# A change to a kernel

A Trainium2 kernel in raw Bass. Each change is traced through the code before it is run; then its result is given, and at the end why.

## The inputs

From the reference program:

~~~python
kernel_name = 'mk_adaln_ffn_d2_seqx_r4_3d198b'
~~~

The reference program's inputs, by name, type and shape:

~~~text
x: float32 [32, 64, 1024]
cond_128: float32 [32, 128]
fside_S_0: float32 [64]
L0_cond_W0: float32 [128, 128]
L0_cond_b0: float32 [128]
L0_cond_W1: float32 [128, 128]
L0_cond_b1: float32 [128]
L0_cond_W2: float32 [128, 8]
L0_cond_b2: float32 [8]
L0_cond_weight: float32 [8, 64, 64, 1]
L0_cond_bias_k: float32 [8, 64]
L0_ffn_weight: float32 [1024, 1024]
L0_ffn_bias: float32 [1024]
L0_ffn_gate_w: float32 [8, 1024]
L0_ffn_in_channel_scale: float32 [8, 1024]
L0_ffn_out_channel_scale: float32 [8, 1024]
L1_cond_weight: float32 [64, 16, 9]
L1_cond_c_weight: float32 [64, 128]
L1_ffn_W: float32 [1024, 1024]
L1_ffn_b: float32 [1024]
L1_ffn_Wq: float32 [256, 1024]
L1_ffn_Wk: float32 [256, 1024]
L1_ffn_A: float32 [8, 16, 1024]
L1_ffn_Bm: float32 [8, 1024, 16]
~~~

## The kernel

This version passes the check below. Parts that the changes do not touch are left out, as marked.

~~~python
from contextlib import ExitStack
import concourse.bass as bass
from concourse import mybir
F32 = mybir.dt.float32
F32R = mybir.dt.float32r
ALU = mybir.AluOpType
ACT = mybir.ActivationFunctionType
AX = mybir.AxisListType
P = 128
B, S, H = 32, 64, 1024
TILES = B * S // P
PAIRS = TILES // 2
L8 = H // P
HALF = 512
E = 8
K8 = 8
R = 16
DK = 32
GROUPS, CG, TAPS = 4, 16, 9
NBG = 2 * GROUPS
NB = P + 1
NQK = 2 * E * DK
NA = E * R
NW = NQK + NA + HALF
C_W0, C_W1, C_W2 = 0, 128, 256
# ... lines 26 to 31 stand in the diff
    x1_dram = nc.dram_tensor("x1_scratch", (TILES * P, H), F32, kind="Internal").ap()
    rows_dram = nc.dram_tensor("token_rows_scratch", (2, B, S), F32, kind="Internal").ap()
    aggb_row = rows_dram[0:1].rearrange("a b s -> a (b s)")
    ctx_row = rows_dram[1:2].rearrange("a b s -> a (b s)")
    ctx = ExitStack()
    with ctx:
        def sb(name, shape, dt=F32):
            return ctx.enter_context(nc.sbuf_tensor(name, shape, dt))
        def sem(name):
            return ctx.enter_context(nc.semaphore(name))
        def sems(name):
            return [sem(f"{name}{p}") for p in range(2)]
        cst = sb("cst", [P, C_END])
        rws = sb("rws", [64, R_END])
        late = sb("late", [P, 2 * L8 * HALF], F32R)
        early = sb("early", [P, 2, L8, NW], F32R)
        lora = sb("lora", [P, 2, H], F32R)
        band = sb("band", [P, 2, 2 * GROUPS, P], F32R)
        stage = sb("stage", [P, 2, NW])
        scale_w = sb("scale_w", [64, H], F32R)
        parts = sb("parts", [P, 2, 2, L8, P], F32R)
        work = sb("work", [P, 4, H])
        xs = sb("xs", [P, 2, H])
        shared = sb("shared", [P, 2 * NBG * NB])
        taps = sb("taps", [P, 2, NBG, NB], F32R)
        bias_bc = sb("bias_bc", [P, H])
        row_bc = sb("row_bc", [P, 2, P])
        routing = sb("routing", [P, 4, 4, E], F32R)
        routing_t = sb("routing_t", [64, P], F32R)
        gate = sb("gate", [P, 64])
        qk = sb("qk", [P, 2, NQK // 2])
        wh = sb("wh", [P, NA])
        wh_t = sb("wh_t", [P, 2, P], F32R)
        hid = sb("hid", [P, 2, B])
        att = sb("att", [B, 64])
        att_t = sb("att_t", [K8, B])
        tok_rows = sb("tok_rows", [B, 2, S])
        signs = late[:, :].rearrange("p (c n) -> p c n", c=L8)
        wlate_s = late[:, :].rearrange("p (a c n) -> p a c n", a=2, c=L8)
        y_t = work[:, 0, :].rearrange("p (c t) -> p c t", c=L8)
        os_sb = work[:, 1, :]
        resid = work[:, 2:4, :]
        mix_w = work[0:K8, :, :].rearrange("k a n -> k (a n)").rearrange("k (o i) -> k o i", o=S)
        agg = shared[:, 0:B * S]
        agg_bo = agg.rearrange("p (b o) -> p b o", b=B)
        raw = shared[:, :].rearrange("p (a n r) -> p a n r", a=2, n=NBG)
        ident = cst[:, C_ID:C_ID + P]
        bank = [ctx.enter_context(nc.psum_tensor(f"bank{k}", [P, HALF], F32)) for k in range(8)]
# ... lines 80 to 85 left out
        x_loaded = sems("x_loaded")
        aggb_loaded = sems("aggb_loaded")
        ctx_loaded = sems("ctx_loaded")
        stage_loaded = sems("stage_loaded")
        stage_hi = sems("stage_hi")
        stage_lo = sems("stage_lo")
# ... lines 92 to 101 left out
        agg_zeroed = sem("agg_zeroed")
        agg_done = sem("agg_done")
        agg_ready = sem("agg_ready")
# ... lines 105 to 107 left out
        y_done = sem("y_done")
        y_biased = sem("y_biased")
        logits_done = sem("logits_done")
# ... lines 111 to 118 left out
        routing_copied = sem("routing_copied")
        in_scale_done = sem("in_scale_done")
        out_scale_done = sem("out_scale_done")
        u_ready = sem("u_ready")
        u_hi = sem("u_hi")
        u_lo = sem("u_lo")
        ffn0_done = sem("ffn0_done")
        out_scale_ready = sem("out_scale_ready")
        scaled = sem("scaled")
        xb_ready = sem("xb_ready")
        x1_ready = sem("x1_ready")
        x1_stored = sems("x1_stored")
        pads_zeroed = sem("pads_zeroed")
        raw_loaded = sems("raw_loaded")
        taps_hi = sem("taps_hi")
        taps_lo = sem("taps_lo")
        conv_done = sem("conv_done")
        z_biased = sem("z_biased")
        z_hi = sem("z_hi")
        z_lo = sem("z_lo")
        qk_done = sem("qk_done")
# ... lines 140 to 142 left out
        score_max = sem("score_max")
        score_exp = sem("score_exp")
        score_rcp = sem("score_rcp")
        weights_ready = sem("weights_ready")
        lora_done = sem("lora_done")
        wh_ready = sem("wh_ready")
        wh_turned = sem("wh_turned")
# ... lines 150 to 155 stand in the diff
        out_stored = sems("out_stored")
        block = ctx.enter_context(nc.Block())
        def tile_rows(dram, t):
            return dram[bass.ds(t * P, P), :]
        @block.sync
        def _(sp):
            def load_x(i, p):
                sp.dma_start(xs[:, p, :], tile_rows(x, 2 * i + p)).then_inc(x_loaded[p], 16)
            def load_row(row, i, p, loaded):
                src = row[0:1, bass.ds((2 * i + p) * P, P)]
                sp.dma_start(row_bc[:, p, :], src.broadcast_to([P, P])).then_inc(loaded[p], 16)
            def load_stage(p, src, n):
                sp.dma_start(stage[:, p, 0:n], src).then_inc(stage_loaded[p], 16)
            sp.dma_start(cst[:, :], consts).then_inc(consts_loaded, 16)
# ... lines 170 to 174 left out
            for c in range(2):
                load_stage(c, wsign[:, c, :], H)
            sp.wait_ge(scale_ready, 1)
            sp.dma_start(bias_bc[:, :], bias0.broadcast_to([P, H])).then_inc(bias0_loaded, 16)
# ... lines 179 to 183 left out
            sp.wait_ge(stage_hi[0], 4)
            load_stage(0, wearly[:, 0, :], NW)
            sp.wait_ge(stage_hi[1], 4)
            load_stage(1, toep, H)
            def store_x1(i, p, both):
                sp.wait_ge(x1_ready, both)
                sp.dma_start(tile_rows(x1_dram, 2 * i + p), resid[:, p, :]).then_inc(x1_stored[p], 16)
            def step0(i, p):
                both = 4 * i + 2 * p + 2
                sp.wait_ge(xb_ready, both)
                sp.wait_ge(y_biased, both)
# ... lines 195 to 197 left out
            sp.wait_ge(stage_hi[1], 5)
            sp.wait_ge(stage_lo[1], 1)
            load_stage(1, bm, H)
            with sp.Fori(0, PAIRS - 1) as i:
                step0(i, 0)
                sp.wait_ge(stage_hi[0], i + 5)
                sp.wait_ge(stage_lo[0], i + 1)
                load_stage(0, wearly[:, bass.ds(i + 1, 1), :].rearrange("p a n -> p (a n)"), NW)
                step0(i, 1)
            last = PAIRS - 1
            for p in range(2):
                sp.wait_ge(y_biased, 4 * last + 2 * p + 2)
                load_row(ctx_row, 0, p, ctx_loaded)
            def load_raw(i, p):
                sp.wait_ge(x1_stored[p], 16 * (i + 1))
                src = tile_rows(x1_dram, 2 * i + p).rearrange("(n c) (l q) -> l c n q", c=CG, l=L8)
                half = L8 // 2
                for lo in range(2):
                    for l in range(half):
                        part = (lo * half + l) * CG
                        at = 1 - lo
                        sp.dma_start(raw[part:part + CG, p, :, at:at + P],
                                     src[(1 - lo) * half + l]).then_inc(raw_loaded[p], 16)
            sp.wait_ge(pads_zeroed, 2)
            load_raw(0, 0)
            load_raw(0, 1)
# ... lines 224 to 244 stand in the diff
            with sp.Fori(0, PAIRS - 1) as i:
                for p in range(2):
                    both = 4 * i + 2 * p + 2
                    sp.wait_ge(taps_lo, both)
                    sp.wait_ge(z_biased, both)
                    load_raw(i + 1, p)
                    load_row(ctx_row, i + 1, p, ctx_loaded)
                    store_out(i, p, both)
# ... lines 253 to 261 stand in the diff
            pe.wait_ge(consts_loaded, 16)
            mm(bank[0][:, 0:B], cst[:, C_W0:C_W0 + P], cst[:, C_CT:C_CT + B], start=True, stop=True).then_inc(mlp_done, 1)
            mm(bank[1][0:B, 0:S], cst[:, C_CT:C_CT + B], cst[:, C_CW:C_CW + S], start=True, stop=True).then_inc(ctx_done, 1)
            pe.wait_ge(mlp_act, 1)
            mm(bank[0][:, B:2 * B], cst[:, C_W1:C_W1 + P], hid[:, 0, :], start=True, stop=True).then_inc(mlp_done, 1)
            pe.wait_ge(mlp_act, 2)
            mm(bank[2][0:B, 0:K8], hid[:, 1, :], cst[:, C_W2:C_W2 + K8], start=True, stop=True).then_inc(mlp_done, 1)
            pe.wait_ge(att_step, 5)
            nc.tensor.transpose(bank[3][0:K8, 0:B], att[:, 32:32 + K8], ident[0:B, 0:B]).then_inc(att_turned, 1)
            pe.wait_ge(att_t_ready, 1)
            pe.wait_ge(rows_loaded, 16)
            mm(bank[0][0:B, 0:S], att_t[:, :], rws[0:K8, R_BK:R_BK + S], start=True, stop=True).then_inc(aggb_done, 1)
# ... lines 274 to 282 stand in the diff
                pe.wait_ge(x_loaded[p], 16 * (i + 1))
                for h in range(2):
                    for c in range(4):
# ... lines 286 to 349 stand in the diff
                period0(i, 0, i, 1)
# ... lines 351 to 405 stand in the diff
            pe.wait_ge(stage_lo[1], 2)
            pe.wait_ge(z_biased, 2)
# ... lines 408 to 434 stand in the diff
            for k in range(2):
                act.wait_ge(mlp_done, k + 1)
                do(hid[:, k, :], bank[0][:, k * B:(k + 1) * B], ACT.Gelu,
                   bias=cst[:, C_B0 + k:C_B0 + k + 1]).then_inc(mlp_act, 1)
            act.wait_ge(att_step, 2)
            do(att[:, 16:16 + K8], att[:, 0:K8], ACT.Exp, bias=att[:, 8:9], accum_out=att[:, 9:10]).then_inc(att_exp, 1)
            act.wait_ge(scales_loaded, 16)
            do(scale_w[:, :], bias_bc[0:64, :], ACT.Copy).then_inc(scale_hi, 1)
            def sign_chunk(c):
                p = c % 2
                act.wait_ge(stage_loaded[p], 16 * (c // 2 + 1))
                do(signs[:, c, :], stage[:, p, 0:H], ACT.Sign).then_inc(stage_hi[p], 1)
# ... lines 447 to 460 stand in the diff
                do(gate[:, 8:16], bank[2][:, 0:E], ACT.Exp, bias=gate[:, 0:1], accum_out=gate[:, 1:2]).then_inc(gate_exp, 1)
# ... lines 462 to 469 stand in the diff
            by_token = lambda a, h: a[:, :, 64 * h:64 * h + 64]
            def copy_out_scale(i, p, reused):
                for h in range(2):
                    act.wait_ge(out_scale_done, 4 * i + 2 * p + h + 1)
                    if reused:
                        act.wait_ge(x1_ready, 4 * i + 2 * p - 1 + h)
                    do(os_sb[:, h * HALF:(h + 1) * HALF], bank[6 + h][:, :], ACT.Copy).then_inc(out_scale_ready, 1)
            def round_stage(p, n, loaded, dst):
                act.wait_ge(stage_loaded[p], loaded)
                do(dst, stage[:, p, 0:n], ACT.Copy).then_inc(stage_hi[p], 1)
            def tile0(i, p, reused=True, fresh=False):
                gate_exps(i, p)
                copy_routing(i, p)
                if not fresh:
                    act.wait_ge(ffn0_done, 4 * i + 2 * p - 2)
                round_parts(i, p, u_ready, u_hi, by_block)
                copy_out_scale(i, p, reused)
            tile0(0, 0, False, True)
            round_stage(1, H, 16 * 5, band[:, 0, :, :].rearrange("p a n -> p (a n)"))
            tile0(0, 1, True, True)
            with act.Fori(0, PAIRS - 1) as i:
                round_stage(0, NW, (i + 5) * 16, early[:, 0, bass.ds(i, 1), :].rearrange("p a n -> p (a n)"))
                tile0(i + 1, 0)
                tile0(i + 1, 1)
            def round_taps(i, p, first=False):
                act.wait_ge(raw_loaded[p], (i + 1) * (16 * L8))
                if not first:
                    act.wait_ge(conv_done, 4 * i + 2 * p)
                do(taps[:, 0, :, :], raw[:, p, :, :], ACT.Copy).then_inc(taps_hi, 1)
            round_taps(0, 0, True)
            round_stage(0, NW, 16 * 12, early[:, 0, L8 - 1, :])
            round_stage(1, H, 16 * 6, lora[:, 0, :])
# ... lines 502 to 512 stand in the diff
                act.wait_ge(score_max, 4 * i + 2 * p + 2)
# ... lines 514 to 522 stand in the diff
                period1(i, 0, i, 1, i + 1)
                period1(i, 1, i + 1, 0, i + 1)
            last = PAIRS - 1
            period1(last, 0, last, 1, None)
            period1(last, 1, None, None, None)
        @block.vector
        def _(dve):
# ... lines 530 to 532 left out
            v.tensor_tensor(tok_rows[:, 1, :], bank[1][0:B, 0:S], rws[0:B, R_FS:R_FS + S], ALU.add).then_inc(tok_rows_ready, 1)
            dve.wait_ge(mlp_done, 3)
            v.tensor_tensor(att[:, 0:K8], bank[2][0:B, 0:K8], rws[0:B, R_B2:R_B2 + K8], ALU.add).then_inc(att_step, 1)
# ... lines 536 to 542 left out
            v.tensor_copy(att_t[:, :], bank[3][0:K8, 0:B]).then_inc(att_t_ready, 1)
            dve.wait_ge(aggb_done, 1)
            v.tensor_copy(tok_rows[:, 0, :], bank[0][0:B, 0:S]).then_inc(tok_rows_ready, 1)
            dve.wait_ge(scale_hi, 1)
            v.tensor_scalar(scale_w[:, :], scale_w[:, :].bitcast(F32), rws[:, R_SG:R_SG + 1], None,
                            ALU.mult).then_inc(scale_signed, 1)
            dve.wait_ge(scale_signed, 1)
            v.scalar_tensor_tensor(scale_w[:, :], bias_bc[0:64, :], rws[:, R_LO:R_LO + 1], scale_w[:, :].bitcast(F32),
                                   ALU.mult, ALU.add).then_inc(scale_ready, 1)
            v.memset(routing[:, 2:4, :, :].bitcast(F32), 0.0).then_inc(routing_zeroed, 1)
            dve.wait_ge(agg_zeroed, 1)
            for k in range(4):
# ... lines 555 to 566 stand in the diff
                t1 = 2 * i + p + 1
                dve.wait_ge(logits_done, t1)
                v.tensor_reduce(gate[:, 0:1], bank[2][:, 0:E], AX.X, ALU.max, negate=True).then_inc(gate_max, 1)
                dve.wait_ge(gate_exp, t1)
                v.reciprocal(gate[:, 4:5], gate[:, 1:2]).then_inc(gate_rcp, 1)
                dve.wait_ge(gate_rcp, t1)
                dve.wait_ge(routing_ready, t1 - 1)
                v.tensor_scalar(gate[:, 32:40], gate[:, 8:16], gate[:, 4:5], None, ALU.mult).then_inc(gate_prob, 1)
                dve.wait_ge(gate_prob, t1)
                prob = gate[:, 32:40].rearrange("p (a b e) -> p a b e", a=1, b=1).broadcast_to([P, 2, 2, E])
                v.tensor_copy(routing[:, 0:2, 0:2, :], prob).then_inc(routing_hi, 1)
                dve.wait_ge(routing_hi, t1)
                v.tensor_tensor(routing[:, 0:2, 2:4, :], prob, routing[:, 0:2, 0:2, :].bitcast(F32),
                                ALU.subtract).then_inc(routing_ready, 1)
            def scale_in(i, p):
                for h in range(2):
                    dve.wait_ge(in_scale_done, 4 * i + 2 * p + h + 1)
# ... lines 584 to 591 stand in the diff
            def scale_out(i, p, h):
                dve.wait_ge(ffn0_done, 4 * i + 2 * p + h + 1)
                dve.wait_ge(out_scale_ready, 4 * i + 2 * p + h + 1)
                o = os_sb[:, h * HALF:(h + 1) * HALF]
                v.tensor_tensor(o, bank[4 + h][:, :], o, ALU.mult).then_inc(scaled, 1)
            by_block = lambda a, h: a[:, 4 * h:4 * h + 4, :]
            by_token = lambda a, h: a[:, :, 64 * h:64 * h + 64]
            def period0(i, p, ni, q, last_y=False):
                add_mix_bias(ni, q)
# ... lines 601 to 603 left out
                route(ni, q)
                scale_out(i, p, 0)
                scale_in(ni, q)
                take_rest(ni, q, u_hi, u_lo, by_block)
                scale_out(i, p, 1)
            add_mix_bias(0, 0, True)
            route(0, 0)
            scale_in(0, 0)
            take_rest(0, 0, u_hi, u_lo, by_block)
            with dve.Fori(0, PAIRS - 1) as i:
                period0(i, 0, i, 1)
                period0(i, 1, i + 1, 0)
# ... lines 616 to 625 stand in the diff
                    v.tensor_tensor(zt, bank[h][:, :].rearrange("p (n l c) -> p n l c", n=4, l=L8),
                                    add.broadcast_to([P, 4, L8, CG]), ALU.add).then_inc(z_biased, 1)
            dve.wait_ge(u_lo, 2 * TILES)
# ... lines 629 to 634 stand in the diff
                v.tensor_tensor(qk[:, 1, :], bank[2][:, 0:NQK // 2], qk[:, 0, :], ALU.mult).then_inc(qk_mult, 1)
                dve.wait_ge(qk_mult, t1)
                v.tensor_reduce(gate[:, 24:32], qk[:, 1, :].rearrange("p (e d) -> p e d", e=E), AX.X,
                                ALU.add).then_inc(scores_ready, 1)
                dve.wait_ge(scores_ready, t1)
                v.tensor_reduce(gate[:, 5:6], gate[:, 24:32], AX.X, ALU.max, negate=True).then_inc(score_max, 1)
                dve.wait_ge(score_max, 2 * t1 - 1)
                v.tensor_scalar(gate[:, 2:3], gate[:, 5:6], float(DK) ** -0.5, None, ALU.mult).then_inc(score_max, 1)
                dve.wait_ge(score_exp, t1)
                v.reciprocal(gate[:, 6:7], gate[:, 3:4]).then_inc(score_rcp, 1)
                dve.wait_ge(score_rcp, t1)
                dve.wait_ge(lora_done, t1)
                w = gate[:, 16:24].rearrange("p (e a) -> p e a", a=1).broadcast_to([P, E, R])
                v.scalar_tensor_tensor(wh[:, :].rearrange("p (e r) -> p e r", e=E), w, gate[:, 6:7],
# ... lines 649 to 659 stand in the diff
                    o = resid[:, p, h * HALF:(h + 1) * HALF]
                    v.tensor_tensor(o, bank[4 + 2 * p + h][:, :], o, ALU.add).then_inc(out_ready, 1)
            with dve.Fori(0, PAIRS - 1) as i:
                period1(i, 0, i, 1)
                period1(i, 1, i + 1, 0)
            period1(last, 0, last, 1)
            period1(last, 1, None, None)
        @block.gpsimd
        def _(pool):
            g = nc.gpsimd
            g.memset(agg, 0.0).then_inc(agg_zeroed, 1)
            def add_bias0(i, p, first_tiles=False):
# ... lines 672 to 674 left out
                g.tensor_tensor(resid[:, p, :], xs[:, p, :], bias_bc[:, :], ALU.add).then_inc(xb_ready, 2)
            def make_x1(i, p):
                pool.wait_ge(xb_ready, 4 * i + 2 * p + 2)
                for h in range(2):
                    pool.wait_ge(scaled, 4 * i + 2 * p + h + 1)
                    cols = slice(h * HALF, (h + 1) * HALF)
                    g.tensor_tensor(resid[:, p, cols], os_sb[:, cols], resid[:, p, cols], ALU.add).then_inc(x1_ready, 1)
            def rest_of_stage(p, n, rounded, dst, hi):
                pool.wait_ge(stage_hi[p], rounded)
                g.tensor_tensor(dst, stage[:, p, 0:n], hi.bitcast(F32), ALU.subtract).then_inc(stage_lo[p], 1)
            pool.wait_ge(agg_done, 4)
# ... lines 686 to 688 left out
            rest_of_stage(1, H, 5, band[:, 1, :, :].rearrange("p a n -> p (a n)"),
                          band[:, 0, :, :].rearrange("p a n -> p (a n)"))
            with pool.Fori(0, PAIRS - 1) as i:
                make_x1(i, 0)
                chunk = [early[:, a, bass.ds(i, 1), :].rearrange("p a n -> p (a n)") for a in range(2)]
                rest_of_stage(0, NW, i + 5, chunk[1], chunk[0])
# ... lines 695 to 697 left out
            last = PAIRS - 1
            def rest_of_taps(i, p):
                pool.wait_ge(taps_hi, 2 * i + p + 1)
                g.tensor_tensor(taps[:, 1, :, :], raw[:, p, :, :], taps[:, 0, :, :].bitcast(F32),
                                ALU.subtract).then_inc(taps_lo, 2)
            make_x1(last, 0)
            rest_of_taps(0, 0)
            rest_of_stage(0, NW, 12, early[:, 1, L8 - 1, :], early[:, 0, L8 - 1, :])
# ... lines 706 to 714 stand in the diff
                g.tensor_tensor(resid[:, p, :], resid[:, p, :], bias_bc[:, :], ALU.add).then_inc(resid_ready, 1)
            with pool.Fori(0, PAIRS - 1) as i:
                for p in range(2):
                    add_bias1(i, p)
                    rest_of_taps(i + 1, p)
            add_bias1(last, 0)
            add_bias1(last, 1)
_INS = ["x", "consts", "rows", "mix", "wsign", "scales", "bias0", "toep", "wearly", "wlate", "bm", "bias1"]
def lay_out(a):
# ... lines 724 to 726 left out
    perm = lambda w, axis: np.moveaxis(np.moveaxis(w, axis, -1).reshape(*np.moveaxis(w, axis, -1).shape[:-1], P, L8)
                                       .swapaxes(-1, -2).reshape(np.moveaxis(w, axis, -1).shape), -1, axis)
    turned = lambda w: w.reshape(w.shape[0], P, L8).transpose(1, 2, 0)
# ... lines 730 to 733 left out
    consts[:, C_CW:C_CW + S] = f["L1_cond_c_weight"].T
    consts[:, C_CT:C_CT + B] = f["cond_128"].T
    consts[:, C_B0] = f["L0_cond_b0"]
    consts[:, C_B1] = f["L0_cond_b1"]
    consts[:, C_GATE:C_GATE + L8 * E] = turned(f["L0_ffn_gate_w"]).reshape(P, L8 * E)
    consts[:, C_ID:C_ID + P] = np.eye(P, dtype=np.float32)
    rows = z(64, R_END)
    rows[0:B, R_B2:R_B2 + K8] = f["L0_cond_b2"]
    rows[0:B, R_FS:R_FS + S] = f["fside_S_0"]
    rows[0:K8, R_BK:R_BK + S] = f["L0_cond_bias_k"]
    is_lo = (np.arange(64) // E) % 2
    rows[:, R_LO] = is_lo
    rows[:, R_SG] = 1 - 2 * is_lo
    mix = f["L0_cond_weight"].reshape(K8, S * S)
# ... lines 748 to 750 left out
    cw = f["L1_cond_weight"].reshape(GROUPS, CG, CG, TAPS)
    toep = z(2, L8, CG, GROUPS, L8, CG)
    for l in range(L8):
        for k in range(TAPS):
            m = l + k
            toep[m // L8, m % L8, :, :, l, :] = cw[:, :, :, k].transpose(2, 0, 1)
    toep = toep.transpose(1, 2, 0, 3, 4, 5).reshape(P, 2 * GROUPS * P)
    w1 = turned(perm(f["L1_ffn_W"], 0))
    wearly = np.concatenate([turned(f["L1_ffn_Wq"]), turned(f["L1_ffn_Wk"]),
                             turned(f["L1_ffn_A"].reshape(NA, H)), w1[:, :, 0:HALF]], axis=2)
    bm = perm(f["L1_ffn_Bm"], 1).transpose(0, 2, 1).reshape(NA, H)
    return dict(x=perm(f["x"], 2).reshape(TILES * P, H), consts=consts, rows=rows, mix=mix, wsign=wsign,
                scales=scales, bias0=perm(f["L0_ffn_bias"], 0)[None], toep=toep, wearly=wearly,
                wlate=w1[:, :, HALF:], bm=bm, bias1=perm(f["L1_ffn_b"], 0)[None])
def kernel(**inputs):
# ... lines 766 to 775 left out
    out = nc.dram_tensor("out_tokens", (TILES * P, H), F32, kind="ExternalOutput").ap()
# ... lines 777 to 779 left out
    return got.reshape(B, S, L8, P).swapaxes(2, 3).reshape(B, S, H)
~~~

## The check

Each version is built for the chip and then run in the instruction-level simulator with its race detector on. The run must end, and the outputs must be finite and agree with the reference within bounds. A version can fail by a data race, a semaphore race, a deadlock, NaN or inf, wrong values, a read of memory that it has not written, or a refusal by the build. The simulator fills memory that was never written with NaN and refuses most reads of bytes that still belong to an earlier tile.

## Change 1, to the kernel above

~~~diff
--- before.py
+++ after.py
@@ -26,6 +26,8 @@
 C_CW, C_CT, C_B0, C_B1 = 264, 328, 360, 361
 C_GATE, C_ID = 362, 426
 C_END = 554
+PRODUCTS = ((0, 0), (0, 1), (1, 0))
+LOGITS_AT, TURN_AT, CONV0_AT = 3, 23, 16
 R_B2, R_FS, R_BK, R_LO, R_SG = 0, 8, 72, 136, 137
 R_END = 138
 def adaln_ffn_kernel(nc, x, consts, rows, mix, wsign, scales, bias0, toep, wearly, wlate, bm, bias1, out):
@@ -150,6 +152,9 @@
         wh_hi = sem("wh_hi")
         wh_lo = sem("wh_lo")
         ffn1_done = sem("ffn1_done")
+        late_loaded = sems("late_loaded")
+        late_hi = sem("late_hi")
+        late_lo = sem("late_lo")
         resid_loaded = sems("resid_loaded")
         resid_ready = sem("resid_ready")
         out_ready = sem("out_ready")
@@ -224,21 +229,19 @@
             sp.wait_ge(xb_ready, 2 * TILES)
             sp.dma_start(bias_bc[:, :], bias1.broadcast_to([P, H])).then_inc(bias1_loaded, 16)
             store_x1(last, 0, 4 * last + 2)
+            pairs = wlate.rearrange("q (k c) n -> k q (c n)", c=2)
+            for k in range(2):
+                sp.dma_start(xs[:, k, :], pairs[k]).then_inc(late_loaded[k], 16)
             for p in range(2):
                 sp.wait_ge(stage_hi[p], (12, 6)[p])
                 sp.wait_ge(stage_lo[p], (8, 2)[p])
-                load_stage(p, wlate[:, p, :], HALF)
+                sp.dma_start(stage[:, p, 0:H], pairs[2 + p]).then_inc(late_loaded[p], 16)
             store_x1(last, 1, 4 * last + 4)
             def load_resid(i, p):
                 sp.dma_start(resid[:, p, :], tile_rows(x1_dram, 2 * i + p)).then_inc(resid_loaded[p], 16)
             for p in range(2):
                 sp.wait_ge(x1_stored[p], 16 * PAIRS)
                 load_resid(0, p)
-            for c in range(2, L8):
-                p = c % 2
-                sp.wait_ge(stage_hi[p], (12, 6)[p] + c // 2)
-                sp.wait_ge(stage_lo[p], (8, 2)[p] + c // 2)
-                load_stage(p, wlate[:, c, :], HALF)
             def store_out(i, p, both):
                 sp.wait_ge(out_ready, both)
                 sp.dma_start(tile_rows(out, 2 * i + p), resid[:, p, :]).then_inc(out_stored[p], 16)
@@ -253,9 +256,12 @@
                     sp.wait_ge(out_stored[p], 16 * (i + 1))
                     load_resid(i + 1, p)
             store_out(last, 0, 4 * last + 2)
-            store_out(last, 1, 4 * last + 4)
+            for h in range(2):
+                sp.wait_ge(out_ready, 4 * last + 3 + h)
+                cols = slice(h * HALF, (h + 1) * HALF)
+                sp.dma_start(tile_rows(out, TILES - 1)[:, cols], resid[:, 1, cols]).then_inc(out_stored[1], 16)
             for p in range(2):
-                sp.wait_ge(out_stored[p], 16 * PAIRS)
+                sp.wait_ge(out_stored[p], 16 * (PAIRS + p))
         @block.tensor
         def _(pe):
             mm = nc.tensor.matmul
@@ -274,9 +280,12 @@
             pe.wait_ge(mix_loaded, 16)
             for o in range(S):
                 k, at = 4 + o // 16, (o % 16) * B
-                for h in range(2):
-                    last = mm(bank[k][64 * h:64 * h + 64, at:at + B], mix_w[:, o, :], att_t[:, :],
+                if o < S - 1:
+                    last = mm(bank[k][:, at:at + B], mix_w[:, o:o + 2, :].rearrange("k o i -> k (o i)"), att_t[:, :],
                               start=True, stop=True)
+                else:
+                    mm(bank[k][0:64, at:at + B], mix_w[:, o, :], att_t[:, :], start=True, stop=True)
+                    last = mm(bank[k][64:128, at:at + B], mix_w[:, 0, :], att_t[:, :], start=True, stop=True)
                 if o % 16 == 15:
                     last.then_inc(agg_done, 1)
             def product_y(i, p):
@@ -286,64 +295,69 @@
                         at = (4 * h + c) * P
                         last = mm(bank[h][:, c * P:(c + 1) * P], xs[:, p, at:at + P],
                                   agg[:, bass.ds((2 * i + p) * P, P)], start=True, stop=True)
-                last.then_inc(y_done, 1)
-            def product_logits(i, p):
-                pe.wait_ge(y_biased, 4 * i + 2 * p + 2)
-                for c in range(L8):
-                    last = mm(bank[2][:, 0:E], y_t[:, c, :], cst[:, C_GATE + c * E:C_GATE + (c + 1) * E],
-                              start=(c == 0), stop=(c == L8 - 1))
-                last.then_inc(logits_done, 1)
-            def product_scales(i, p):
+                    last.then_inc(y_done, 1)
+            def logits_step(i, p, c):
+                if c % 4 == 0:
+                    pe.wait_ge(y_biased, 4 * i + 2 * p + 1 + c // 4)
+                last = mm(bank[2][:, 0:E], y_t[:, c, :], cst[:, C_GATE + c * E:C_GATE + (c + 1) * E],
+                          start=(c == 0), stop=(c == L8 - 1), skip_group_check=True)
+                if c == L8 - 1:
+                    last.then_inc(logits_done, 1)
+            def turn_routing(i, p):
                 pe.wait_ge(routing_ready, 2 * i + p + 1)
                 nc.tensor.transpose(bank[3][:, 0:P], routing[:, :, :, :].bitcast(F32).rearrange("p a b e -> p (a b e)"),
                                     ident).then_inc(routing_turned, 1)
-                pe.wait_ge(routing_copied, 2 * i + p + 1)
-                for h in range(2):
-                    for c in range(4):
-                        at = (4 * h + c) * P
-                        last = mm(bank[2 + h][:, c * P:(c + 1) * P], scale_w[0:32, at:at + P], routing_t[0:32, :],
-                                  start=True, stop=True)
+            def in_scale_step(i, p, c):
+                if c == 0:
+                    pe.wait_ge(routing_copied, 2 * i + p + 1)
+                last = mm(bank[2 + c // 4][:, c % 4 * P:(c % 4 + 1) * P], scale_w[0:32, c * P:(c + 1) * P],
+                          routing_t[0:32, :], start=True, stop=True, skip_group_check=True)
+                if c % 4 == 3:
                     last.then_inc(in_scale_done, 1)
+            def product_out_scale():
                 for h in range(2):
                     mm(bank[6 + h][:, :], routing_t[32:64, :], scale_w[32:64, h * HALF:(h + 1) * HALF],
                        start=True, stop=True).then_inc(out_scale_done, 1)
-            def product_ffn0(p, h, blocks):
-                for c in blocks:
-                    for a in range(2):
-                        last = mm(bank[4 + h][:, :], parts[:, p, a, c, :], signs[:, c, h * HALF:(h + 1) * HALF],
-                                  start=(c == 0 and a == 0), stop=(c == L8 - 1 and a == 1))
-                if blocks[-1] == L8 - 1:
+            def ffn0_step(i, p, k, first_tile=False):
+                h, c, a = k // 16, k % 16 // 2, k % 2
+                if k in (0, 8):
+                    pe.wait_ge(u_hi, 4 * i + 2 * p + 1 + k // 8)
+                    pe.wait_ge(u_lo, 4 * i + 2 * p + 1 + k // 8)
+                if k % 16 == 0 and not first_tile:
+                    pe.wait_ge(scaled, 4 * i + 2 * p - 1 + h)
+                if first_tile and h == 0 and a == 0:
+                    pe.wait_ge(stage_hi[c % 2], c // 2 + 1)
+                last = mm(bank[4 + h][:, :], parts[:, p, a, c, :], signs[:, c, h * HALF:(h + 1) * HALF],
+                          start=(k % 16 == 0), stop=(k % 16 == 15), skip_group_check=True)
+                if k % 16 == 15:
                     last.then_inc(ffn0_done, 1)
-            first, second = range(L8 // 2), range(L8 // 2, L8)
-            def ffn0_a(i, p, first_tile=False):
-                pe.wait_ge(u_hi, 4 * i + 2 * p + 2)
-                pe.wait_ge(u_lo, 4 * i + 2 * p + 2)
-                if not first_tile:
-                    pe.wait_ge(scaled, 4 * i + 2 * p - 1)
-                product_ffn0(p, 0, first)
-            def ffn0_b(i, p):
-                product_ffn0(p, 0, second)
-                pe.wait_ge(scaled, 4 * i + 2 * p)
-                product_ffn0(p, 1, first)
             pe.wait_ge(agg_ready, 8)
             product_y(0, 0)
-            product_logits(0, 0)
+            for c in range(L8):
+                logits_step(0, 0, c)
             pe.wait_ge(scale_ready, 1)
             pe.wait_ge(routing_zeroed, 1)
-            product_scales(0, 0)
+            turn_routing(0, 0)
+            for c in range(L8):
+                in_scale_step(0, 0, c)
+            product_out_scale()
             def period0(i, p, ni, q, first_tile=False):
                 pe.wait_ge(y_biased, 4 * i + 2 * p + 2)
                 product_y(ni, q)
-                if first_tile:
-                    for k in range(2):
-                        pe.wait_ge(stage_hi[k], 4)
-                ffn0_a(i, p, first_tile)
-                pe.wait_ge(u_ready, 4 * i + 2 * p + 2)
-                product_logits(ni, q)
-                ffn0_b(i, p)
+                for k in range(32):
+                    ffn0_step(i, p, k, first_tile)
+                    if k == LOGITS_AT:
+                        pe.wait_ge(u_ready, 4 * i + 2 * p + 2)
+                    if LOGITS_AT <= k < LOGITS_AT + L8:
+                        logits_step(ni, q, k - LOGITS_AT)
+                    if k == TURN_AT:
+                        turn_routing(ni, q)
+                    if k >= 26:
+                        in_scale_step(ni, q, k - 26)
+                for c in range(6, L8):
+                    in_scale_step(ni, q, c)
                 pe.wait_ge(out_scale_ready, 4 * i + 2 * p + 2)
-                product_scales(ni, q)
-                product_ffn0(p, 1, second)
+                product_out_scale()
             period0(0, 0, 0, 1, True)
             period0(0, 1, 1, 0)
             with pe.Fori(1, PAIRS - 1) as i:
@@ -351,55 +365,65 @@
                 period0(i, 1, i + 1, 0)
             last_i = PAIRS - 1
             period0(last_i, 0, last_i, 1)
-            def product_conv(i, p):
-                pe.wait_ge(taps_hi, 2 * i + p + 1)
-                pe.wait_ge(taps_lo, 4 * i + 2 * p + 2)
-                for n in range(NBG):
-                    dst = bank[n // 4][:, (n % 4) * P:(n % 4 + 1) * P]
-                    k = 0
-                    for s in range(2):
-                        for a, b in ((0, 0), (0, 1), (1, 0)):
-                            last = mm(dst, taps[:, a, n, s:s + P], band[:, b, s * GROUPS + n % 4, :],
-                                      start=(k == 0), stop=(k == 5))
-                            k += 1
-                    if n % 4 == 3:
-                        last.then_inc(conv_done, 1)
-            ffn0_a(last_i, 1)
-            ffn0_b(last_i, 1)
-            pe.wait_ge(y_biased, 2 * TILES)
-            pe.wait_ge(stage_hi[1], 5)
-            pe.wait_ge(stage_lo[1], 1)
-            product_conv(0, 0)
-            product_ffn0(1, 1, second)
-            def split_product(dst, lhs, rhs, blocks, start, stop):
-                n = len(blocks)
-                for j, c in enumerate(blocks):
-                    for k, (a, b) in enumerate(((0, 0), (0, 1), (1, 0))):
-                        last = mm(dst, lhs(a, c), rhs(b, c), start=(start and j == 0 and k == 0),
-                                  stop=(stop and j == n - 1 and k == 2))
-                return last
-            blocks = list(range(L8))
-            def period1(i, p, ni, q):
-                zp = lambda a, c: parts[:, p, a, c, :]
+            def conv_step(i, p, j):
+                if j == 0:
+                    pe.wait_ge(taps_hi, 2 * i + p + 1)
+                    pe.wait_ge(taps_lo, 4 * i + 2 * p + 2)
+                n, s, (a, b) = j // 6, j % 6 // 3, PRODUCTS[j % 3]
+                last = mm(bank[n // 4][:, (n % 4) * P:(n % 4 + 1) * P], taps[:, a, n, s:s + P],
+                          band[:, b, s * GROUPS + n % 4, :], start=(j % 6 == 0), stop=(j % 6 == 5), skip_group_check=True)
+                if j % 24 == 23:
+                    last.then_inc(conv_done, 1)
+            for k in range(32):
+                ffn0_step(last_i, 1, k)
+                if k == CONV0_AT:
+                    pe.wait_ge(y_biased, 2 * TILES)
+                    pe.wait_ge(stage_hi[1], 5)
+                    pe.wait_ge(stage_lo[1], 1)
+                if k >= CONV0_AT:
+                    per = 48 // (32 - CONV0_AT)
+                    for j in range(per * (k - CONV0_AT), per * (k - CONV0_AT + 1)):
+                        conv_step(0, 0, j)
+            def z_step(dst, w, p, k, close=True):
+                c, (a, b) = k // 3, PRODUCTS[k % 3]
+                return mm(dst, parts[:, p, a, c, :], w(b, c), start=(k == 0), stop=(close and k == 23),
+                          skip_group_check=True)
+            def period1(i, p, ni, q, late_ready=None):
                 pe.wait_ge(z_hi, 4 * i + 2 * p + 2)
                 pe.wait_ge(z_lo, 4 * i + 2 * p + 2)
-                split_product(bank[2][:, :], zp, lambda b, c: early[:, b, c, 0:NQK], blocks, True, True).then_inc(qk_done, 1)
-                split_product(bank[3][:, 0:NA], zp, lambda b, c: early[:, b, c, NQK:NQK + NA], blocks, True, True)\
-                    .then_inc(lora_done, 1)
-                if ni is not None:
-                    product_conv(ni, q)
-                o0, o1 = bank[4 + 2 * p], bank[5 + 2 * p]
-                split_product(o0[:, :], zp, lambda b, c: early[:, b, c, NQK + NA:NW], blocks, True, False)
+                for k in range(24):
+                    last_qk = z_step(bank[2][:, :], lambda b, c: early[:, b, c, 0:NQK], p, k)
+                    if k == 23:
+                        last_qk.then_inc(qk_done, 1)
+                    last_h = z_step(bank[3][:, 0:NA], lambda b, c: early[:, b, c, NQK:NQK + NA], p, k)
+                    if k == 23:
+                        last_h.then_inc(lora_done, 1)
+                o = [bank[4 + 2 * p], bank[5 + 2 * p]]
+                j = 0
+                for k in range(24):
+                    z_step(o[0][:, :], lambda b, c: early[:, b, c, NQK + NA:NW], p, k, False)
+                    for _ in range(2 if k < 8 else 1):
+                        if ni is not None:
+                            conv_step(ni, q, j)
+                        j += 1
                 pe.wait_ge(wh_ready, 2 * i + p + 1)
                 nc.tensor.transpose(bank[3][:, 0:P], wh[:, :], ident).then_inc(wh_turned, 1)
-                return zp, o0, o1
-            def period1_end(i, p, zp, o0, o1):
-                split_product(o1[:, :], zp, lambda b, c: wlate_s[:, b, c, :], blocks, True, False)
+                if late_ready:
+                    pe.wait_ge(late_hi, 4)
+                    pe.wait_ge(late_lo, 4)
+                for k in range(24):
+                    z_step(o[1][:, :], lambda b, c: wlate_s[:, b, c, :], p, k, False)
+                    if j < 48:
+                        if ni is not None:
+                            conv_step(ni, q, j)
+                        j += 1
                 pe.wait_ge(wh_hi, 2 * i + p + 1)
                 pe.wait_ge(wh_lo, 2 * i + p + 1)
-                for h, o in enumerate((o0, o1)):
-                    split_product(o[:, :], lambda a, c: wh_t[:, a, :], lambda b, c: lora[:, b, h * HALF:(h + 1) * HALF],
-                                  [0], False, True).then_inc(ffn1_done, 1)
+                for h in range(2):
+                    for k, (a, b) in enumerate(PRODUCTS):
+                        last = mm(o[h][:, :], wh_t[:, a, :], lora[:, b, h * HALF:(h + 1) * HALF],
+                                  start=False, stop=(k == 2), skip_group_check=True)
+                    last.then_inc(ffn1_done, 1)
             pe.wait_ge(stage_hi[0], 12)
             pe.wait_ge(stage_lo[0], 8)
             pe.wait_ge(stage_hi[1], 6)
@@ -408,27 +432,23 @@
             pe.wait_ge(scaled, 2 * TILES)
             pe.wait_ge(u_ready, 2 * TILES)
             pe.wait_ge(out_scale_ready, 2 * TILES)
-            rest = period1(0, 0, 0, 1)
-            for p in range(2):
-                pe.wait_ge(stage_hi[p], (12, 6)[p] + 4)
-                pe.wait_ge(stage_lo[p], (8, 2)[p] + 4)
-            period1_end(0, 0, *rest)
+            period1(0, 0, 0, 1, True)
             def gates(i, p):
                 pe.wait_ge(qk_mult, 2 * i + p)
                 pe.wait_ge(z_biased, 4 * i + 2 * p + 2)
             gates(0, 1)
-            period1_end(0, 1, *period1(0, 1, 1, 0))
+            period1(0, 1, 1, 0)
             with pe.Fori(1, PAIRS - 1) as i:
                 for p in range(2):
                     gates(i, p)
                     pe.wait_ge(out_ready, 4 * i + 2 * p - 2)
-                    period1_end(i, p, *period1(i, p, i + p, 1 - p))
+                    period1(i, p, i + p, 1 - p)
             gates(last_i, 0)
             pe.wait_ge(out_ready, 4 * last_i - 2)
-            period1_end(last_i, 0, *period1(last_i, 0, last_i, 1))
+            period1(last_i, 0, last_i, 1)
             gates(last_i, 1)
             pe.wait_ge(out_ready, 4 * last_i)
-            period1_end(last_i, 1, *period1(last_i, 1, None, None))
+            period1(last_i, 1, None, None)
         @block.scalar
         def _(act):
             do = nc.scalar.activation
@@ -447,14 +467,7 @@
                 if c + 2 < L8:
                     act.wait_ge(stage_hi[p], c // 2 + 1)
                     act.dma_start(stage[:, p, 0:H], wsign[:, c + 2, :]).then_inc(stage_loaded[p], 16)
-            for c in range(2):
-                sign_chunk(c)
-            for k in range(4):
-                act.wait_ge(agg_zeroed, 1)
-                act.wait_ge(agg_done, k + 1)
-                src = bank[4 + k][64:128, :].rearrange("p (o b) -> p b o", b=B)
-                do(agg_bo[64:128, 1::2, 16 * k:16 * k + 16], src[:, 1::2, :], ACT.Copy).then_inc(agg_ready, 1)
-            for c in range(2, L8):
+            for c in range(L8):
                 sign_chunk(c)
             def gate_exps(i, p):
                 act.wait_ge(gate_max, 2 * i + p + 1)
@@ -462,8 +475,8 @@
             def copy_routing(i, p):
                 act.wait_ge(routing_turned, 2 * i + p + 1)
                 do(routing_t[:, :], bank[3][0:64, 0:P], ACT.Copy).then_inc(routing_copied, 1)
-            def round_parts(i, p, ready, done, cols):
-                for h in range(2):
+            def round_parts(i, p, ready, done, cols, halves=(0, 1)):
+                for h in halves:
                     act.wait_ge(ready, 4 * i + 2 * p + h + 1)
                     do(cols(parts[:, p, 0], h), cols(y_t, h), ACT.Copy).then_inc(done, 1)
             by_block = lambda a, h: a[:, 4 * h:4 * h + 4, :]
@@ -502,11 +515,11 @@
             act.wait_ge(ffn0_done, 2 * TILES - 2)
             round_parts(0, 0, z_biased, z_hi, by_token)
             round_taps(0, 1)
-            for c in range(L8):
-                p = c % 2
-                if c == 0:
-                    act.wait_ge(ffn0_done, 2 * TILES)
-                round_stage(p, HALF, 16 * ((12, 6)[p] + c // 2 + 1), wlate_s[:, 0, c, :])
+            act.wait_ge(ffn0_done, 2 * TILES)
+            for k in range(4):
+                act.wait_ge(late_loaded[k % 2], 16 * (k // 2 + 1))
+                src = xs[:, k, :] if k < 2 else stage[:, k - 2, 0:H]
+                do(wlate_s[:, 0, 2 * k:2 * k + 2, :].rearrange("p c n -> p (c n)"), src, ACT.Copy).then_inc(late_hi, 1)
             def period1(i, p, ni, q, nni):
                 act.wait_ge(qk_done, 2 * i + p + 1)
                 do(qk[:, 0, :], bank[2][:, NQK // 2:NQK], ACT.Copy).then_inc(k_copied, 1)
@@ -514,9 +527,11 @@
                 do(gate[:, 16:24], gate[:, 24:32], ACT.Exp, bias=gate[:, 2:3], scale=float(DK) ** -0.5,
                    accum_out=gate[:, 3:4]).then_inc(score_exp, 1)
                 if ni is not None:
-                    round_parts(ni, q, z_biased, z_hi, by_token)
+                    round_parts(ni, q, z_biased, z_hi, by_token, (0,))
                 act.wait_ge(wh_turned, 2 * i + p + 1)
                 do(wh_t[:, 0, :], bank[3][:, 0:P], ACT.Copy).then_inc(wh_hi, 1)
+                if ni is not None:
+                    round_parts(ni, q, z_biased, z_hi, by_token, (1,))
                 if nni is not None:
                     round_taps(nni, p)
             with act.Fori(0, PAIRS - 1) as i:
@@ -555,12 +570,18 @@
                 dve.wait_ge(agg_done, k + 1)
                 src = bank[4 + k][0:64, :].rearrange("p (o b) -> p b o", b=B)
                 v.tensor_copy(agg_bo[0:64, 0::2, 16 * k:16 * k + 16], src[:, 0::2, :]).then_inc(agg_ready, 1)
+                src = bank[4 + k][64:128, :].rearrange("p (o b) -> p b o", b=B)
+                n = 16 if k < 3 else 15
+                ins = v.tensor_copy(agg_bo[64:128, 1::2, 16 * k + 1:16 * k + 1 + n], src[:, 1::2, 0:n])
+                if k == 3:
+                    ins = v.tensor_copy(agg_bo[64:128, 1::2, 0:1], src[:, 1::2, 15:16])
+                ins.then_inc(agg_ready, 1)
             def add_mix_bias(i, p, first_tile=False):
-                dve.wait_ge(y_done, 2 * i + p + 1)
                 dve.wait_ge(aggb_loaded[p], 16 * (i + 1))
                 if not first_tile:
                     dve.wait_ge(u_lo, 4 * i + 2 * p)
                 for h in range(2):
+                    dve.wait_ge(y_done, 4 * i + 2 * p + h + 1)
                     v.tensor_tensor(y_t[:, 4 * h:4 * h + 4, :], bank[h][:, :].rearrange("p (c t) -> p c t", c=4),
                                     row_bc[:, p:p + 1, :].broadcast_to([P, 4, P]), ALU.add).then_inc(y_biased, 1)
             def route(i, p):
@@ -584,8 +605,8 @@
                     y_h = y_t[:, 4 * h:4 * h + 4, :]
                     v.tensor_tensor(y_h, bank[2 + h][:, :].rearrange("p (c t) -> p c t", c=4), y_h,
                                     ALU.mult).then_inc(u_ready, 1)
-            def take_rest(i, p, rounded, done, cols):
-                for h in range(2):
+            def take_rest(i, p, rounded, done, cols, halves=(0, 1)):
+                for h in halves:
                     dve.wait_ge(rounded, 4 * i + 2 * p + h + 1)
                     v.tensor_tensor(cols(parts[:, p, 1], h), cols(y_t, h), cols(parts[:, p, 0], h).bitcast(F32),
                                     ALU.subtract).then_inc(done, 1)
@@ -616,10 +637,10 @@
             last = PAIRS - 1
             period0(last, 0, last, 1, True)
             scale_out(last, 1, 0)
-            def add_context(i, p):
+            def add_context(i, p, halves=(0, 1)):
                 dve.wait_ge(ctx_loaded[p], 16 * (i + 1))
                 dve.wait_ge(z_lo, 4 * i + 2 * p)
-                for h in range(2):
+                for h in halves:
                     dve.wait_ge(conv_done, 4 * i + 2 * p + h + 1)
                     zt = y_t[:, :, 64 * h:64 * h + 64].rearrange("p l (n c) -> p n l c", c=CG)
                     add = row_bc[:, p:p + 1, 64 * h:64 * h + 64].rearrange("p l (n c) -> p n l c", c=CG)
@@ -629,6 +650,14 @@
             add_context(0, 0)
             take_rest(0, 0, z_hi, z_lo, by_token)
             scale_out(last, 1, 1)
+            def rest_of_late(k):
+                dve.wait_ge(late_hi, k + 1)
+                cols = slice(2 * k, 2 * k + 2)
+                hi, lo = (wlate_s[:, a, cols, :].rearrange("p c n -> p (c n)") for a in range(2))
+                src = xs[:, k, :] if k < 2 else stage[:, k - 2, 0:H]
+                v.tensor_tensor(lo, src, hi.bitcast(F32), ALU.subtract).then_inc(late_lo, 1)
+            rest_of_late(1)
+            rest_of_late(3)
             def period1(i, p, ni, q):
                 t1 = 2 * i + p + 1
                 dve.wait_ge(k_copied, t1)
@@ -649,11 +678,14 @@
                                        bank[3][:, 0:NA].rearrange("p (e r) -> p e r", e=E),
                                        ALU.mult, ALU.mult).then_inc(wh_ready, 1)
                 if ni is not None:
-                    add_context(ni, q)
-                    take_rest(ni, q, z_hi, z_lo, by_token)
+                    add_context(ni, q, (0,))
                 dve.wait_ge(wh_hi, t1)
                 v.tensor_tensor(wh_t[:, 1, :], bank[3][:, 0:P], wh_t[:, 0, :].bitcast(F32),
                                 ALU.subtract).then_inc(wh_lo, 1)
+                if ni is not None:
+                    take_rest(ni, q, z_hi, z_lo, by_token, (0,))
+                    add_context(ni, q, (1,))
+                    take_rest(ni, q, z_hi, z_lo, by_token, (1,))
                 dve.wait_ge(resid_ready, t1)
                 for h in range(2):
                     dve.wait_ge(ffn1_done, 4 * i + 2 * p + h + 1)
@@ -706,9 +738,11 @@
             rest_of_stage(1, H, 6, lora[:, 1, :], lora[:, 0, :])
             make_x1(last, 1)
             rest_of_taps(0, 1)
-            for c in range(L8):
-                p = c % 2
-                rest_of_stage(p, HALF, (12, 6)[p] + c // 2 + 1, wlate_s[:, 1, c, :], wlate_s[:, 0, c, :])
+            for k in (0, 2):
+                pool.wait_ge(late_hi, k + 1)
+                hi, lo = (wlate_s[:, a, 2 * k:2 * k + 2, :].rearrange("p c n -> p (c n)") for a in range(2))
+                src = xs[:, k, :] if k < 2 else stage[:, k - 2, 0:H]
+                g.tensor_tensor(lo, src, hi.bitcast(F32), ALU.subtract).then_inc(late_lo, 1)
             pool.wait_ge(bias1_loaded, 16)
             def add_bias1(i, p):
                 pool.wait_ge(resid_loaded[p], 16 * (i + 1))
~~~

### Trace

1. Hunks in order.
 - Constants: `PRODUCTS`, `LOGITS_AT, TURN_AT, CONV0_AT = 3, 23, 16`.
 - New semaphores: `late_loaded` (two), `late_hi`, `late_lo`.
 - sync: `wlate` comes in four pairs of chunks, two into `xs`, two into `stage`. The last output store is split in halves on `out_stored[1]`.
 - tensor, mix: 128-column `mix_w` operands into banks 4-7. `y_done` now counts halves.
 - tensor, period 0: logits, in-scale and ffn0 are interleaved step by step over banks 2-5. `product_out_scale` fills banks 6, 7.
 - tensor, period 1: conv (banks 0, 1) is interleaved with ffn0 and then with the z products (banks 2-7).
 - scalar: agg copies removed, late rounding in four pieces, `round_parts` split by halves.
 - vector: takes over the agg copies, `y_done` per half, `rest_of_late(1)` and `(3)`, halves in period 1.
 - gpsimd: late rest for k = 0, 2.

2. Mix: does the shifted layout reach the right output columns? For o < 63, `mix_w[:, o:o + 2, :]` puts o in partitions 0-63 and o+1 in 64-127 at column slot o. Upper slot 16k+j therefore holds o = 16k+j+1. The copy `agg_bo[64:128, 1::2, 16 * k + 1:16 * k + 1 + n]` from slots 0..n-1 fits: k=0 writes 1..16, k=2 writes 33..48, k=3 with n=15 writes 49..63. Slot 63's upper half holds `mix_w[:, 0, :]`, and `[..., 0:1]` from `15:16` takes it. `agg_ready` gets 2 per bank, 8 in all, as `pe.wait_ge(agg_ready, 8)` needs. The first k=3 upper copy has no increment, but VectorE is strict FIFO by the Trainium skill's TensorE page and the next copy carries one. Column bounds are 0..63, inside S.

3. `y_done`: `last.then_inc(y_done, 1)` now lies inside the h loop. Tile 0 gives 1, 2; tile 15 gives 31, 32. The reader waits `4 * i + 2 * p + h + 1`: 1, 2 first and 31, 32 last. It reads bank 0 while TensorE fills bank 1, which are different banks. Closed.

4. Period 0, tile t=0 (i=0, p=0). At k=0 the waits are u_hi, u_lo >= 1; at k=8, >= 2. With `first_tile`, signs chunk c is awaited by `stage_hi[c % 2] >= c // 2 + 1`; c=7 needs `stage_hi[1] >= 4`, which the eight sign chunks supply. At k=3 `u_ready >= 2` frees banks 2 and 3 before logits of tile 1 enter bank 2 at k=3..10. At k=23 the transpose needs `routing_ready >= 2`, which VectorE's `route(ni, q)` gives before `scale_out`, so no circle. In-scale c=0 at k=26 awaits `routing_copied`, and c=7 follows the loop. Does anything overwrite `routing_t` too early? The previous `product_out_scale()` precedes the next transpose in TensorE order, and MATMULs complete in order.

5. For tile 9 (i=4, p=1), k=0 and k=16 wait `scaled` 17 and 18, tile 8's halves; VectorE reaches `scale_out(4, 0, 1)` at the end of the preceding period. The accumulation groups of logits and ffn0 lie in different banks, so one `first_mm` cannot clear another's bits.

6. Last ffn0 tile: per = 48 // 16 = 3, so k=16 does j=0..2 and k=31 does j=45..47. `conv_done` rises at j=23 and j=47. Could conv wait on something behind itself? `taps_lo >= 2` needs gpsimd's `make_x1(last, 0)`, which needs `scaled` 30, the same value k=16 awaits; VectorE gave that before `scale_out(last, 1, 0)`. No circle.

7. Period 1, first trip. The z/conv loop issues 16 conv steps for k<8 and 16 after, j=32, so `conv_done` for half 0 is out before the `wh_ready` wait. VectorE issues `wh_ready` before `add_context(ni, q, (0,))`. ScalarE takes half 0 of `round_parts`, then `wh_turned`. The second z loop issues j=32..47, and `wh_lo` is incremented before VectorE waits for half 1. No deadlock. Middle trip (3,1): `out_ready >= 12` frees banks 6, 7 of tile 5. Last: `ni` is None and conv is skipped.

8. Bank 3 holds lora, then the wh transpose, gated by `wh_ready`. The next tile's lora comes after the `wh_hi`, `wh_lo` waits. Bank 2 is gated by `qk_mult`. Closed.

9. Final stores: the loop leaves `out_stored[1]` at 7*16; two more give 9*16 = `16 * (PAIRS + 1)`. That wait needs the full total, so two DMAs in flight do no harm.

10. Late buffers. Is `xs` free when overwritten? sync has waited `y_biased` through 32, which follows the last product_y, and `xb_ready` 32, which follows gpsimd's last read. The `stage` slots are gated by `stage_hi`/`stage_lo` 12, 8 and 6, 2. `late` aliases `signs`, and ScalarE waits `ffn0_done` 32 first. The pieces 0..3 are each 1024 wide on both sides; `late_lo` collects 2 from gpsimd and 2 from VectorE. Bytes are sound.

11. The semaphore of those loads:
 `sp.dma_start(xs[:, k, :], pairs[k]).then_inc(late_loaded[k], 16)`
 `sp.dma_start(stage[:, p, 0:H], pairs[2 + p]).then_inc(late_loaded[p], 16)`
 `late_loaded[0]` thus receives 16 from the `xs[:, 0, :]` load and 16 from the `stage[:, 0, 0:H]` load. ScalarE waits `late_loaded[0] >= 16` for k=0 and reads `xs[:, 0, :]`. Is the first load complete before the second is issued?

12. Between them sync waits `stage_hi[0] >= 12` and `stage_lo[0] >= 8`. The first is from `round_stage(0, NW, 16 * 12, ...)`, the second from gpsimd's `rest_of_stage(0, NW, 12, ...)`; both concern the early chunk. ScalarE's `late_loaded` waits come later in its program, so neither value depends on `late_loaded`. Both DMAs can be in flight, and the same holds for index 1.

13. Does sharing the sync queue order them? The Trainium skill's DMA page says completion is not FIFO per issuing engine, and that two DMAs in flight sharing a semaphore can let an earlier wait pass before its data has landed. So the wait for 16 can be met by increments of the stage load while `xs[:, 0, :]` is still landing. Contrast with `load_raw`: its eight DMAs share a semaphore, but the wait is for all 128, so no wrong subset can meet it. Here the first wait is for half of the possible total.

14. Weighing: counts, bank groups, aliases and cycles hold where printed. The shared `late_loaded[p]` is an ordering fault in the program itself, whatever the timing; its data effect is only possible, since sync may issue the second load long after the first. The doubt is whether the detector credits same-queue DMAs with order. Forecast: a semaphore race at the `late_loaded` waits for k=0 or k=1.

Verdict before the run: it fails with a semaphore race (chance of passing: 27 in 100).

### Result

The version failed with a semaphore race.

~~~text
SemaphoreRace: Activation (I-2082) waits for semaphore $181 late_loaded0 >= 16, which can be met by SP (I-173) (incremented it to 16) and also by SP (I-177) (incremented it to 32): on hardware the wait may pass after either.
~~~

## Trying a fix

Steps 11 to 13 found this fault: I-173 is the `xs[:, 0, :]` load, I-177 the `stage[:, 0, 0:H]` load, and I-2082 the wait for 16 on `late_loaded0`. Index 1 has the same pairing. Returning both `stage` loads to `stage_loaded[p]` separates the pairs.

~~~diff
--- before.py
+++ after.py
@@ -236,5 +236,5 @@
                 sp.wait_ge(stage_hi[p], (12, 6)[p])
                 sp.wait_ge(stage_lo[p], (8, 2)[p])
-                sp.dma_start(stage[:, p, 0:H], pairs[2 + p]).then_inc(late_loaded[p], 16)
+                load_stage(p, pairs[2 + p], H)
             store_x1(last, 1, 4 * last + 4)
             def load_resid(i, p):
@@ -518,5 +518,8 @@
             act.wait_ge(ffn0_done, 2 * TILES)
             for k in range(4):
-                act.wait_ge(late_loaded[k % 2], 16 * (k // 2 + 1))
+                if k < 2:
+                    act.wait_ge(late_loaded[k], 16)
+                else:
+                    act.wait_ge(stage_loaded[k - 2], 16 * (13, 7)[k - 2])
                 src = xs[:, k, :] if k < 2 else stage[:, k - 2, 0:H]
                 do(wlate_s[:, 0, 2 * k:2 * k + 2, :].rearrange("p c n -> p (c n)"), src, ACT.Copy).then_inc(late_hi, 1)
~~~

Each `late_loaded` semaphore now receives one load and is awaited at 16. The `stage` loads are the 13th on `stage_loaded[0]` and the 7th on `stage_loaded[1]`; `stage_hi` 12 and 6 order them after the waits for `16 * 12` and `16 * 6`. The last split store waits for its full total. The remaining risk is a second fault in the interleaved products that the race report hid, since the wait counts themselves recount correctly. Chance of passing: 88 in 100.

The patched version passed the check.

The run confirms that separate counts for the `xs` and `stage` loads remove the race and that no second fault lay behind it in the simulator; the patched version was not run on a chip. The patch cures the fault. It adds no wait on sync, so the `xs` and `stage` loads may still be in flight together, and it gives up no part of the change.

## Why change 1 failed

For the DMA loads here, a wait for part of a semaphore's total is sound only if each later increment is ordered after that wait or after the increments it counted. This rests on the message and on the Trainium skill's DMA page. Before the change each `wlate` load used `stage_loaded[p]` and followed a `stage_hi[p]` increment that came after ScalarE's wait for the previous load. On a chip ScalarE could round stale `xs` bytes; how often is not run.

The trace in hindsight. The forecast was right, and steps 11 to 13, which decided it, hold. The doubt in step 14, whether the detector credits same-queue DMAs with order, is settled: it does not here. Recounted, the 8 for `agg_ready`, the 144 of `out_stored[1]` and the 4 of `late_lo` agree with the code. Step 2 on the `mix_w` operand, step 6 on `scaled` and step 10 on `xs` being free lean partly on left-out lines; the patched version's pass supports them in the simulator only.

To carry over. When a wait asks for only part of what the loads on its semaphore add, check that each later load is issued only after that wait has passed, or after the loads it counts are known to have completed; otherwise wait for the full total or give each load in flight its own semaphore, since one queue does not order completions.
